# A change to a kernel

A Trainium2 kernel in Tile for eight cores. Each change is traced through the code before it is run; then its result is given, and at the end why.

## The inputs

From the reference program:

~~~python
kernel_name = 'mk_adaln_d1_jaxref_r8_78a280'
~~~

The reference program's inputs, by name, type and shape, before any split over the cores:

~~~text
L0_attn_x: bfloat16 [16, 256, 128]
L0_attn_time_decay: bfloat16 [1, 1, 128]
L0_attn_time_first: bfloat16 [1, 1, 128]
L0_attn_time_mix_k: bfloat16 [1, 1, 128]
L0_attn_time_mix_v: bfloat16 [1, 1, 128]
L0_attn_time_mix_r: bfloat16 [1, 1, 128]
L0_attn_Wk: bfloat16 [128, 128]
L0_attn_Wv: bfloat16 [128, 128]
L0_attn_Wr: bfloat16 [128, 128]
L0_attn_Wo: bfloat16 [128, 128]
L0_ffn_gate_w: bfloat16 [8, 128]
L0_ffn_w1: bfloat16 [8, 512, 128]
L0_ffn_w2: bfloat16 [8, 128, 512]
L0_ffn_w3: bfloat16 [8, 512, 128]
L0_c: bfloat16 [16, 128]
L0_wmod: bfloat16 [128, 768]
~~~

## The kernel

This version passes the check below.

~~~python
from contextlib import ExitStack
import concourse.bass as bass
from concourse.masks import make_identity
from concourse import mybir
F32 = mybir.dt.float32
BF16 = mybir.dt.bfloat16
F16 = mybir.dt.float16
U32 = mybir.dt.uint32
I32 = mybir.dt.int32
ALU = mybir.AluOpType
ACTF = mybir.ActivationFunctionType
AX = mybir.AxisListType
ET = mybir.EngineType
R8 = [list(range(8))]
EIGHT = ("core_a", "core_b", "hbm")
ORDER = """
csx vf1 vf2 st0 rsa0 dum csa csr rsb0 c2h csm c2l modm1 W128 wt0 xh0 moda vf0 W128 xt0 wa0 gt0 mc0 modm2 h0
om1 vf3 st1 wb0 rsa1 wt1 wdx wdm om2 wt2 modc rsb1 wb1 wa1 k0 g2 v0 xh1 g1 mc4 g3 wb2 wa2 gc0 xt1 sp0 dd0 fa10
vf4 h1 fe10 fa20 num fe20 r0 ea20 ea10 g4 k1 sb0 vcp0 ee20 nv0 sp1 dd1 erA0 ee10 f2v0 sa0 gs0 d1a0 d1b0 wos
erB0 fa21 ea11 d20 fa11 fe21 W1280 wot ea21 fe11 v1 f2v1 nu0 rcA0 rcB0 woc ee11 na0 sb1 gbt gt2 yT0 r1 d1a1
sa1 ee21 wo0 erA1 d1b1 gt1 erB1 gbc x20 s20 nu1 W1408 gwt r2a0 nv1 r2b0 d21 na1 rcA1 gwc xh20 rcB1 W1536 xt20
gc1 gc2 yT1 W1024 wo1 h20 A0 tab h2f0 S0 x21 gs1 gate0 A1 s21 R0L R0ma R0mb R0Ln W640 A2 S1 R0D R0Z1 S2 gs2
r2a1 R0ib R0ia R0Z2 R0E R0OH A3 R0X r2b1 W384 A4 R0K1 S3 xh21 xt21 B0 R0T1 S4 h2f1 R0K2 R0T2 h21 R0E1 R0sm
R0rs A5 B1 A6 R0OS S5 R0wt gate1 M0 S6 R1L wb_mm0 A7 wb_c0 wtp0 M1 S7 A8 wb_mm1 R1ma wr0 X01 S8 B2 wb_c1 wtd0
R1Ln P0 A9 R1mb P1 R1ib D0 R1D R1Z1 R1ia R1E A10 B3 S9 D1 R1Z2 A11 R1X X02 S10 M2 B4 D2 R1K1 R1OH A12 R1T1 M3
R1K2 R1T2 S11 C4 R1E1 S12 M4 B5 R1sm R1rs R1OS A13 X03 B6 D3 A14 D4 X05 S13 S14 A15 B7 R1wt M5 C6 wtp1 A16 D5
X04 S15 wr1 wtd1 B8 S16 B9 A17 M7 M8 M6 B10 C9 C10 A18 B11 X06 B12 D6 C11 X07 M12 S17 M10 M11 X100 D7 M9 B13
B14 S18 C13 B15 A19 X105 X111 D8 A20 X103 X115 X117 X114 D9 M15 D10 D11 M13 D12 M14 S20 S19 D13 D14 D15 A21
X101 X104 X102 B16 M16 X107 X110 yb0 A22 S21 S22 B17 B18 A23 M18 X106 C17 D16 B19 ft0 A24 B20 M17 S23 C19 M19
S24 B21 D17 A25 fo0 B22 C20 C22 X112 M21 M20 A26 D18 bc0 B23 S25 B24 B25 D19 A27 D20 M22 M23 D21 X113 D22 C25
S26 S27 D23 A28 B26 M24 yb10 S28 B27 C27 B28 ft10 M26 M25 fo10 M27 C28 A29 S29 A30 B29 X116 B30 S30 bc10 B31
A31 D24 M29 D25 D26 M28 S31 M30 M31 D27 D28 out0 D29 D30 D31 yg11 fo11 bc11 out11 out10
"""
def input_shard_spec():
    return {
        "L0_attn_x": (EIGHT, None, None),
        "L0_c": (EIGHT, None),
        "L0_ffn_w1": (EIGHT, None, None),
        "L0_ffn_w2": (EIGHT, None, None),
        "L0_ffn_w3": (EIGHT, None, None),
    }
def kernel(tc, ins, outs):
    nc = tc.nc
    V, S, G, T, SP = nc.vector, nc.scalar, nc.gpsimd, nc.tensor, nc.sync
    x_in = ins["L0_attn_x"]
    out = outs[0]
    with (
        ExitStack() as wctx,
        tc.sbuf_pool(name="const", bufs=1) as cp,
        tc.sbuf_pool(name="wts", bufs=1) as wp,
        tc.sbuf_pool(name="att", bufs=2) as ap,
        tc.sbuf_pool(name="moe", bufs=14) as mp,
        tc.psum_pool(name="ps", bufs=2) as pp,
        tc.tile_pool(name="dram", bufs=1, space=bass.MemoryType.DRAM) as dp,
        tc.manual_schedule(engines={ET.PE, ET.Activation, ET.DVE, ET.Pool, ET.SP}),
    ):
        NB = {"A": 2, "K": 2, "R": 3, "Y": 1}
        def bank(tag, dt=F32, n=512):
            return pp.tile([128, n], dt, name="ps" + tag, tag=tag, bufs=NB[tag])
        S.preload_act_table_set("natural_log_exp_and_others")
        x = cp.tile([128, 2, 2, 128], BF16, name="x")
        wl = [wp.tile([128, 512], BF16, name=f"wl{m}") for m in range(3)]
        wq = [wp.tile([128, 128], BF16, name=f"wq{m}") for m in range(4)]
        wmod = wp.tile([128, 768], BF16, name="wmod")
        cT = cp.tile([128, 2], BF16, name="cT")
        vec = [cp.tile([128, 1], BF16, name=f"vec{i}") for i in range(5)]
        gw = wp.tile([8, 128], BF16, name="gw")
        VN = ("time_mix_k", "time_mix_v", "time_mix_r", "time_decay", "time_first")
        def ld_x(q, b):
            q.dma_start(out=x[:, b], in_=x_in[b].rearrange("(p j) c -> p j c", j=2))
        def ld_vec(q, i):
            q.dma_start(out=vec[i][:], in_=ins["L0_attn_" + VN[i]].rearrange("a b c -> c (a b)"))
        def ld_up(q, m, n):
            q.dma_start(out=wl[m][:].rearrange("p (j h) -> p j h", j=4), in_=ins[n][0].rearrange("(p j) h -> p j h", j=4))
        def ld_w(q, i):
            q.dma_start(out=wq[i][:], in_=ins["L0_attn_" + ("Wk", "Wv", "Wr", "Wo")[i]][:, :])
        warm = cp.tile([128, 512], BF16, name="warm")
        V.memset(warm[:], 0.0)
        identf = cp.tile([128, 128], F32, name="identf")
        make_identity(nc, identf[:])
        ident = cp.tile([128, 128], BF16, name="ident")
        V.tensor_copy(ident[:], identf[:])
        epst = cp.tile([128, 1], F32, name="epst")
        V.memset(epst[:], 1e-5)
        wall = [wp.tile([128, 8, 512], BF16, name=f"wall{m}") for m in range(3)]
        cw = wctx.enter_context(tc.collective(replica_groups=R8, shared_outs=[wa[:] for wa in wall], sems=3, stream="w"))
        ld_x(SP, 0)
        S.dma_start(out=cT[:], in_=ins["L0_c"].rearrange("b c -> c b"))
        ld_x(SP, 1)
        ld_vec(G, 0)
        ld_w(G, 1)
        ld_w(SP, 0)
        S.dma_start(out=wmod[:], in_=ins["L0_wmod"][:, :])
        ld_w(G, 2)
        ld_up(S, 0, "L0_ffn_w1")
        ld_up(G, 1, "L0_ffn_w3")
        G.dma_start(out=wl[2][:], in_=ins["L0_ffn_w2"][0])
        ld_vec(SP, 1)
        ld_vec(SP, 2)
        ld_vec(SP, 3)
        ld_vec(SP, 4)
        SP.dma_start(out=gw[:], in_=ins["L0_ffn_gate_w"][:, :])
        ld_w(SP, 3)
        nhalf = cp.tile([128, 1], F32, name="nhalf")
        V.memset(nhalf[:], -0.5)
        c38 = cp.tile([128, 1], F32, name="c38")
        V.memset(c38[:], 38.0)
        iotai = cp.tile([128, 8], U32, name="iotai")
        G.iota(iotai[:], pattern=[[1, 8]], base=0, channel_multiplier=0)
        st_ = [{n: ap.tile([128, 257], F32, name=n) for n in ("h", "pr", "sa", "sb")} for _ in range(2)]
        for s in st_:
            for n, v in (("h", 0.0), ("pr", -1e38), ("sa", 0.0), ("sb", 0.0)):
                V.memset(s[n][:, 0:1], v)
        wps = bank("Y")
        def dummy(n, cols=512):
            for _ in range(n):
                T.matmul(wps[:, 0:cols], lhsT=warm[:, 0:128], rhs=warm[:, 0:cols], start=True, stop=True)
        mod = cp.tile([128, 6, 2], F32, name="mod")
        vecf = cp.tile([128, 5], F32, name="vecf")
        wdec = cp.tile([128, 1], F32, name="wdec")
        nu = cp.tile([128, 1], F32, name="nu")
        wA = [wp.tile([128, 128], F32, name=f"wA{i}") for i in range(3)]
        wB = [wp.tile([128, 128], F32, name=f"wB{i}") for i in range(3)]
        def w_a(i):
            wqp = OPS["wqp"]
            S.activation(wA[i][:], wqp[:, i * 128 : (i + 1) * 128], ACTF.Copy, scale=vecf[:, i : i + 1])
        def w_b(i, act):
            wqp = OPS["wqp"]
            if act:
                S.activation(wB[i][:], wqp[:, i * 128 : (i + 1) * 128], ACTF.Copy, scale=om[:, i : i + 1])
                return
            V.tensor_sub(wB[i][:], wqp[:, i * 128 : (i + 1) * 128], wA[i][:])
        def to_f32(i, eng):
            eng.tensor_copy(vecf[:, i : i + 1], vec[i][:])
        def ln_stats(b, src):
            s = st_[b]
            st = ap.tile([128, 2, 6], F32, name="st")
            mv = ap.tile([128, 2, 2], F32, name="mv")
            for j in range(2):
                V.bn_stats(st[:, j], src[:, j])
            for j in range(2):
                V.bn_aggr(mv[:, j], st[:, j])
            s["mv"] = mv
        def ln_rs_a(b, pool_pow=False):
            s = st_[b]
            s["rs"] = rs = ap.tile([128, 2], F32, name="rs")
            if pool_pow:
                G.tensor_scalar_add(rs[:], s["mv"][:, :, 1], 1e-5)
            else:
                S.activation(rs[:], s["mv"][:, :, 1], ACTF.Ln, bias=epst[:])
        def ln_rs_b(b, pool_pow=False):
            rs = st_[b]["rs"]
            if pool_pow:
                G.tensor_tensor(rs[:], rs[:], nhalf[:].to_broadcast([128, 2]), ALU.pow)
            else:
                S.activation(rs[:], rs[:], ACTF.Exp, scale=-0.5)
        def ln_nm(b):
            s = st_[b]
            nm = ap.tile([128, 2], F32, name="nm")
            V.scalar_tensor_tensor(nm[:], s["mv"][:, :, 0], -1.0, s["rs"][:], ALU.mult, ALU.mult)
            s["nm"] = nm
        def ln_xh(b, src, act):
            s = st_[b]
            dst = ap.tile([128, 2, 128], F32, name="xh")
            for j in range(2):
                if act:
                    S.activation(dst[:, j], src[:, j], ACTF.Identity, bias=s["nm"][:, j : j + 1], scale=s["rs"][:, j : j + 1])
                else:
                    V.tensor_scalar(dst[:, j], src[:, j], s["mv"][:, j, 0:1], s["rs"][:, j : j + 1], ALU.subtract, ALU.mult)
            s["xh"] = dst
        H2F_OWN = ()
        def xh_t2(b):
            s = st_[b]
            s["tf"] = bank("A")
            for j in range(2):
                T.transpose(s["tf"][:, j * 128 : (j + 1) * 128], s["xh"][:, j], identf[:])
        def xh_t(b):
            s = st_[b]
            s["tp"] = bank("A")
            for j in range(2):
                T.transpose(s["tp"][:, j * 128 : (j + 1) * 128], s["xh"][:, j], identf[:])
        woT = wp.tile([128, 2, 128], F16, name="woT")
        gg = cp.tile([128, 2, 2], F32, name="gg")
        gwT = wp.tile([128, 8], F32, name="gwT")
        wog = cp.tile([128, 2, 128], F32, name="wog")
        def wo_scale():
            for b in range(2):
                S.activation(wog[:, b], wq[3][:], ACTF.Copy, scale=gg[:, 0, b : b + 1])
        wst, wpt = {}, {}
        def gather_t(m):
            pt = bank("R", BF16, 512)
            for j in range(4):
                src = wl[m][:, j * 128 : (j + 1) * 128] if m < 2 else wl[2][:].rearrange("p (q j) -> p j q", j=4)[:, j]
                T.transpose(pt[:, j * 128 : (j + 1) * 128], src, ident[:])
            wpt[m] = pt
        def gather_c(m, act):
            wst[m] = wp.tile([128, 512], BF16, name=f"wst{m}")
            if act:
                S.copy(wst[m][:], wpt[m][:])
            else:
                V.tensor_copy(wst[m][:], wpt[m][:])
        def gather_s(m):
            inc = cw.remote_dma_broadcast_einops(wall[m][:], wst[m][:], remote_sem=cw.sems[m], repeat="R p f -> S p R f")
            cw.wait_inc(cw.sems[m], inc, acquire=[wall[m][:]])
        x2 = cp.tile([128, 2, 2, 128], F32, name="x2")
        def h_(b):
            s = st_[b]
            S.activation(s["h"][:, 1:257].rearrange("c (p j) -> c j p", j=2), s["tp"][:, 0:256].rearrange("c (j p) -> c j p", j=2),
                         ACTF.Identity, bias=mod[:, 0, b : b + 1], scale=mod[:, 1, b : b + 1])
        def proj(b, i):
            s = st_[b]
            if i == 0:
                s["k"] = bank("K")[:, 0:256]
            elif i == 1:
                s["vr"] = bank("R")
            dst = s["k"] if i == 0 else s["vr"][:, (i - 1) * 256 : i * 256]
            T.matmul(dst, lhsT=wA[i][:], rhs=s["h"][:, 1:257], start=True, stop=False)
            T.matmul(dst, lhsT=wB[i][:], rhs=s["h"][:, 0:256], start=False, stop=True)
        def att(n, dt=F32):
            return ap.tile([128, 256], dt, name=n)
        def scan_p(b):
            s = st_[b]
            V.tensor_tensor_scan(s["pr"][:, 1:257], wdec[:].to_broadcast([128, 256]), s["k"], -1e38, ALU.add, ALU.max)
        def dd(b):
            s = st_[b]
            s["d"] = att("d")
            V.tensor_sub(s["d"][:], s["k"], s["pr"][:, 0:256])
        def v_copy(b):
            s = st_[b]
            s["v"] = att("v")
            S.copy(s["v"][:], s["vr"][:, 0:256])
        def scan_b(b):
            s = st_[b]
            V.tensor_tensor_scan(s["sb"][:, 1:257], s["f1"][:], s["f2"][:], 0.0, ALU.mult, ALU.add)
        def f2v_(b, eng):
            s = st_[b]
            s["f2v"] = att("f2v")
            eng.tensor_mul(s["f2v"][:], s["f2"][:], s["v"][:] if "v" in s else s["vr"][:, 0:256])
        def scan_a(b):
            s = st_[b]
            V.tensor_tensor_scan(s["sa"][:, 1:257], s["f1"][:], s["f2v"][:], 0.0, ALU.mult, ALU.add)
        def den2(b):
            s = st_[b]
            V.scalar_tensor_tensor(s["den"][:], s["er"][:], 1.0, s["den"][:], ALU.add, ALU.mult)
        def nv_(b, eng):
            s = st_[b]
            s["nv"] = att("nv")
            eng.tensor_mul(s["nv"][:], s["e2"][:], s["v"][:] if "v" in s else s["vr"][:, 0:256])
        def num_(b, eng):
            s = st_[b]
            s["num"] = att("num")
            eng.tensor_mul(s["num"][:], s["e1"][:], s["sa"][:, 0:256])
        def num_add(b, eng):
            s = st_[b]
            eng.tensor_add(s["num"][:], s["num"][:], s["nv"][:])
        def yT_(b, eng):
            s = st_[b]
            s["yT"] = att("yT", F16)
            eng.tensor_mul(s["yT"][:], s["num"][:], s["den"][:])
        def wo_mm(b):
            s = st_[b]
            s["po"] = bank("A")
            for j in range(2):
                T.matmul(s["po"][:, j * 128 : (j + 1) * 128], lhsT=s["yT"][:].rearrange("d (p j) -> d j p", j=2)[:, j], rhs=woT[:, b], start=True, stop=True)
        def x2_(b):
            V.tensor_add(x2[:, b], st_[b]["po"][:, 0:256].rearrange("p (j c) -> p j c", j=2), x[:, b])
        def gate(b):
            s = st_[b]
            lp = bank("A")
            for j in range(2):
                T.matmul(lp[:, j * 8 : (j + 1) * 8], lhsT=s["h2f"][:, j * 128 : (j + 1) * 128], rhs=gwT[:], start=True, stop=True)
            s["lp"] = lp
        def route_ops(b):
            s = st_[b]
            sh = [128, 2, 2, 8]
            L, Ln, m8 = (ap.tile([128, 2, 8], F32, name=n) for n in ("L", "Ln", "m8"))
            i8 = ap.tile([128, 2, 8], U32, name="i8")
            D, Z, OH, E, K = (ap.tile(sh, F32, name=n) for n in ("D", "Z", "OH", "E", "K"))
            sm = ap.tile([128, 2, 2], F32, name="sm")
            wt = ap.tile([128, 2, 8], BF16, name="wt")
            s["wt"] = wt
            Lb = L[:].unsqueeze(2).to_broadcast(sh)
            Mb = m8[:, :, 0:2].unsqueeze(3).to_broadcast(sh)
            return {
                "L": lambda: V.tensor_copy(L[:], s["lp"][:, 0:16].rearrange("p (j e) -> p j e", j=2)),
                "ma": lambda: V.max(m8[:, 0], L[:, 0]),
                "mb": lambda: V.max(m8[:, 1], L[:, 1]),
                "D": lambda: V.tensor_sub(D[:], Lb, Mb),
                "E": lambda: V.tensor_scalar(E[:], D[:], 0.0, 0.5, ALU.min, ALU.mult),
                "X": lambda: S.activation(E[:], E[:], ACTF.Tanh),
                "ia": lambda: V.max_index(i8[:, 0], m8[:, 0], L[:, 0]),
                "ib": lambda: V.max_index(i8[:, 1], m8[:, 1], L[:, 1]),
                "Ln": lambda: V.tensor_scalar_mul(Ln[:], L[:], -1.0),
                "Z1": lambda: V.tensor_tensor(Z[:], Ln[:].unsqueeze(2).to_broadcast(sh), Mb, ALU.max),
                "OH": lambda: V.tensor_tensor(OH[:], iotai[:].unsqueeze(1).unsqueeze(1).to_broadcast(sh),
                                              i8[:, :, 0:2].unsqueeze(3).to_broadcast(sh), ALU.is_equal),
                "Z2": lambda: V.scalar_tensor_tensor(Z[:], D[:], 50.0, Z[:], ALU.mult, ALU.add),
                "K1": lambda: V.tensor_scalar(K[:], Z[:], 0.0, None, ALU.is_ge),
                "K2": lambda: V.scalar_tensor_tensor(K[:, :, 1], OH[:, :, 0], 0.0, K[:, :, 1], ALU.is_equal, ALU.mult),
                "T1": lambda: V.tensor_scalar(D[:], E[:], -0.5, 0.5, ALU.mult, ALU.add),
                "T2": lambda: V.reciprocal(D[:], D[:]),
                "E1": lambda: V.scalar_tensor_tensor(E[:], D[:], -1.0, K[:], ALU.add, ALU.mult),
                "sm": lambda: V.reduce_sum(sm[:], E[:], axis=AX.X),
                "rs": lambda: V.reciprocal(sm[:], sm[:]),
                "OS": lambda: V.tensor_tensor(OH[:], OH[:], sm[:].unsqueeze(3).to_broadcast(sh), ALU.mult),
                "wt": lambda: V.tensor_add(wt[:], OH[:, :, 0], OH[:, :, 1]),
            }
        o = cp.tile([128, 2, 2, 128], BF16, name="o")
        og = [wp.tile([128, 8, 256], BF16, name="og0")]
        oh = [wp.tile([64, 8, 256], BF16, name=f"oh{h}") for h in range(2)]
        wtB = [cp.tile([128, 8, 256], BF16, name=f"wtB{b}") for b in range(2)]
        POOL_MULT = (6, 10, 11, 19, 28)
        DVE_XE = ('X00', 'X01', 'X04', 'X06', 'X101', 'X102', 'X104', 'X107', 'X110', 'X112', 'X113')
        NPE = 2
        ACT_WB, ACT_GC = (1, 2), (0,)
        NPOST = 1
        wbs = {}
        def route_mm(i):
            wbs[i] = wb = bank("A")
            for e in range(2):
                for j in range(2):
                    T.matmul(wb[:, e * 256 + j * 128 : e * 256 + (j + 1) * 128],
                             lhsT=st_[0]["wt"][:, j, 2 * i + e : 2 * i + e + 1].to_broadcast([128, 128]), rhs=ident[:], start=True, stop=True)
        def route_c(i):
            S.copy(wtB[0][:, 2 * i : 2 * i + 2], wbs[i][:].rearrange("p (e t) -> p e t", e=2))
        wrs = [ap.tile([8, 256], BF16, name="wr") for _ in range(2)]
        def dram_t(b):
            wbs["t", b] = bank("A", BF16, 512)
            for j in range(2):
                T.transpose(wbs["t", b][0:8, j * 128 : (j + 1) * 128], st_[b]["wt"][:, j], ident[:])
        def dram_c(b):
            V.tensor_copy(wrs[b][:], wbs["t", b][0:8, 0:256])
        def dram_d(b):
            e0 = 2 * NPE if b == 0 else 0
            wd = dp.tile([8, 256], BF16, name=f"wd{b}")
            SP.dma_start(out=wd[e0:8], in_=wrs[b][e0:8])
            SP.dma_start(out=wtB[b][:, e0:8], in_=wd[e0:8].unsqueeze(0).to_broadcast([128, 8 - e0, 256]))
        yacc = {}
        xes = {}
        hsq = {}
        pbs = {}
        sls = {}
        pas = {}
        def tok(t, h):
            return t[:].rearrange("c (j p) -> c j p", j=2)[:, :, h * 64 : (h + 1) * 64]
        def up(tag, w, rhs, e, q, half):
            ps = bank(tag)
            for k in range(4 if half else 2):
                fc = k if half else 2 * q + k
                n = 128 if half else 256
                dst = ps[:, k * n : (k + 1) * n]
                if half:
                    dst = dst.rearrange("f (j p) -> f j p", j=2)
                T.matmul(dst, lhsT=wall[w][:, e, fc * 128 : (fc + 1) * 128], rhs=rhs, start=True, stop=True)
            return ps
        def up_a1(b, e, q):
            h2 = st_[b]["h2"]
            pas[b, e, q] = up("K", 0, tok(h2, q) if b else h2[:], e, q, b)
        def up_a2(b, e, q):
            sl = mp.tile([128, 512], BF16, name="sl")
            S.activation(sl[:], pas[b, e, q][:], ACTF.Silu)
            sls[b, e, q] = sl
        def xe_(b, e, eng):
            xe = mp.tile([128, 256], BF16, name="xe")
            eng.tensor_mul(xe[:], wtB[b][:, e], st_[b]["h2"][:])
            xes[b, e] = xe
        def xe_half(e, h, eng):
            xe = mp.tile([128, 2, 64], BF16, name="xeh", bufs=16)
            eng.tensor_mul(xe[:], wtB[1][:, e].rearrange("c (j p) -> c j p", j=2)[:, :, h * 64 : (h + 1) * 64], tok(st_[1]["h2"], h))
            xes[1, e, h] = xe
        def up_b(b, e, q):
            if b:
                rhs = xes[1, e, q][:]
            else:
                rhs = (st_[0]["h2"] if e < NPOST else xes[0, e])[:]
            pbs[b, e, q] = up("R", 1, rhs, e, q, b)
        def mult(b, e, q, eng):
            pb, sl = pbs[b, e, q], sls[b, e, q]
            hh = mp.tile([128, 512], BF16, name="hh")
            eng.tensor_mul(hh[:], pb[:], sl[:])
            hsq[b, e, q] = hh
        def b_copy(b, e, q):
            bs = mp.tile([128, 512], BF16, name="bs")
            S.copy(bs[:], pbs[b, e, q][:])
            pbs[b, e, q] = bs
        def post_scale(b, e, q):
            hh = hsq[b, e, q]
            h3 = mp.tile([128, 512], BF16, name="h3")
            V.tensor_mul(h3[:].rearrange("p (k t) -> p k t", k=2), hh[:].rearrange("p (k t) -> p k t", k=2),
                         wtB[b][:, e].unsqueeze(1).to_broadcast([128, 2, 256]))
            hsq[b, e, q] = h3
        def down(b, e, q):
            if (e, q) == (0, 0):
                yacc[b] = bank("Y")[:, 0:256]
            for k in range(4 if b else 2):
                fc = k if b else 2 * q + k
                n = 128 if b else 256
                if b and q:
                    T.matmul(yacc[1][:, 128:256], lhsT=hsq[b, e, q][:, k * n : (k + 1) * n],
                             rhs=wall[2][:, e, fc * 128 : (fc + 1) * 128], start=e == 0 and fc == 0, stop=e == 7 and fc == 3)
                    continue
                T.matmul(yacc[b][:, q * 128 : (q + 1) * 128] if b else yacc[b], lhsT=wall[2][:, e, fc * 128 : (fc + 1) * 128],
                         rhs=hsq[b, e, q][:, k * n : (k + 1) * n], start=e == 0 and fc == 0, stop=e == 7 and fc == 3)
        def half_y(h):
            yb = mp.tile([128, 128], BF16, name="ybh")
            S.activation(yb[:], yacc[1][:, h * 128 : (h + 1) * 128], ACTF.Copy, scale=gg[:, 1, 1:2])
            OPS["ybh", h] = yb
        def half_t(h):
            OPS["fph", h] = fp = bank("A", BF16, 512)
            for j in range(2):
                T.transpose(fp[h * 64 : (h + 1) * 64, j * 128 : (j + 1) * 128], OPS["ybh", h][:, j * 64 : (j + 1) * 64], ident[:])
        def half_o(h):
            r = slice(h * 64, (h + 1) * 64)
            V.tensor_add(o[r, 1], OPS["fph", h][r, 0:256].rearrange("p (j c) -> p j c", j=2), x2[r, 1])
        gbB = cp.tile([128, 128], F32, name="gbB")
        def gb_t():
            OPS["gbp"] = gbp = bank("A")
            T.matmul(gbp[:, 0:128], lhsT=gg[:, 1, 1:2].to_broadcast([128, 128]), rhs=identf[:], start=True, stop=True)
        def last_g():
            V.tensor_mul(yacc[1][:, 128:256], yacc[1][:, 128:256], gbB[:])
        def last_o():
            for j in range(2):
                V.tensor_add(o[64:128, 1, j], yacc[1][j * 64 : (j + 1) * 64, 128:256], x2[64:128, 1, j])
        def half_s(h):
            co = OPS["co"]
            inc = co.remote_dma_broadcast_einops(oh[h][:], o[h * 64 : (h + 1) * 64, 1].rearrange("p j c -> p (j c)"), remote_sem=co.sems[h], repeat="R p f -> S p R f")
            co.wait_inc(co.sems[h], inc, acquire=[oh[h][:]])
        def half_out(h):
            SP.dma_start(out=out.rearrange("(r b) (p j) c -> b p r (j c)", b=2, j=2)[1][h * 64 : (h + 1) * 64], in_=oh[h][:])
        def finish1(b):
            yb = mp.tile([128, 256], BF16, name="yb")
            S.activation(yb[:], yacc[b], ACTF.Copy, scale=gg[:, 1, b : b + 1])
            st_[b]["yb"] = yb
        def finish_t(b):
            yb = st_[b]["yb"]
            st_[b]["fp"] = fp = bank("A", BF16, 512)
            for j in range(2):
                T.transpose(fp[:, j * 128 : (j + 1) * 128], yb[:, j * 128 : (j + 1) * 128], ident[:])
        def finish_o(b):
            V.tensor_add(o[:, b], st_[b]["fp"][:, 0:256].rearrange("p (j c) -> p j c", j=2), x2[:, b])
        def finish_s(b):
            with tc.collective(replica_groups=R8, shared_outs=[og[b][:]], sems=1, stream=f"o{b}") as cc:
                inc = cc.remote_dma_broadcast_einops(og[b][:], o[:, b].rearrange("p j c -> p (j c)"), remote_sem=cc.sems[0], repeat="R p f -> S p R f")
                cc.wait_inc(cc.sems[0], inc, acquire=[og[b][:]])
        def finish_out(b):
            SP.dma_start(out=out.rearrange("(r b) (p j) c -> b p r (j c)", b=2, j=2)[b], in_=og[b][:])
        nw = cp.tile([128, 1], F32, name="nw")
        om = cp.tile([128, 3], F32, name="om")
        cs = cp.tile([128, 2], F32, name="cs")
        rc = cp.tile([128, 2], F32, name="rc")
        cs2 = cp.tile([128, 2, 2], BF16, name="cs2")
        gsg = cp.tile([128, 2, 2], F32, name="gsg")
        graw = mod[:, 2:6:3]
        OPS = {}
        def mod_mm(r):
            if r[0] == 0:
                OPS["modp"] = bank("K")[:, 0:12].rearrange("p (i b) -> p i b", i=6)
            modp = OPS["modp"]
            for i in r:
                for hl in range(2):
                    T.matmul(modp[:, i], lhsT=wmod[:, i * 128 : (i + 1) * 128], rhs=cs2[:, hl], start=hl == 0, stop=hl == 1)
        def wd_neg():
            G.tensor_copy(nw[:], wdec[:])
            G.tensor_scalar_mul(wdec[:], wdec[:], -1.0)
        def act_exp(t, scale=1.0):
            S.activation(t[:], t[:], ACTF.Exp, scale=scale)
        def wo_t1():
            OPS["wop"] = wop = bank("A")
            for b in range(2):
                T.transpose(wop[:, b * 128 : (b + 1) * 128], wog[:, b], identf[:])
        def gw_t1():
            OPS["gwp"] = gwp = bank("A", BF16, 512)
            T.transpose(gwp[:, 0:8], gw[:], ident[0:8, 0:8])
        def wqp_t(i):
            if i == 0:
                OPS["wqp"] = bank("A", BF16, 512)
            T.transpose(OPS["wqp"][:, i * 128 : (i + 1) * 128], wq[i][:], ident[:])
        OPS.update({
            "dum": lambda: (dummy(7), dummy(1, 256)),
            "csx": lambda: S.activation(cs[:], cT[:], ACTF.Exp, scale=-1.0),
            "csa": lambda: V.tensor_scalar_add(cs[:], cs[:], 1.0),
            "csr": lambda: V.reciprocal(rc[:], cs[:]),
            "csm": lambda: V.tensor_mul(cs[:], rc[:], cT[:]),
            "c2h": lambda: V.tensor_mul(cs2[:, 0], rc[:], cT[:]),
            "c2l": lambda: V.tensor_sub(cs2[:, 1], cs[:], cs2[:, 0]),
            "modm1": lambda: mod_mm(range(2)),
            "modm2": lambda: mod_mm(range(2, 6)),
            "mc0": lambda: V.tensor_copy(mod[:, 0], OPS["modp"][:, 0]),
            "moda": lambda: V.tensor_scalar_add(mod[:, 1], OPS["modp"][:, 1], 1.0),
            "modc": lambda: V.tensor_copy(mod[:, 2:6], OPS["modp"][:, 2:6]),
            "mc4": lambda: V.tensor_scalar_add(mod[:, 4], mod[:, 4], 1.0),
            "wdx": lambda: S.activation(wdec[:], vecf[:, 3:4], ACTF.Exp),
            "wdm": wd_neg,
            "num": lambda: G.tensor_scalar_mul(nu[:], vecf[:, 4:5], -1.0),
            "g1": lambda: V.tensor_scalar(gsg[:], graw, 0.0, 2.0, ALU.is_ge, ALU.mult),
            "g2": lambda: V.tensor_scalar(gg[:], graw, 0.25, None, ALU.max),
            "g3": lambda: V.scalar_tensor_tensor(gg[:], graw, -1.0, gg[:], ALU.mult, ALU.max),
            "g4": lambda: V.scalar_tensor_tensor(gg[:], gsg[:], -1.0, gg[:], ALU.add, ALU.mult),
            "wos": wo_scale,
            "wot": wo_t1,
            "woc": lambda: S.copy(woT[:], OPS["wop"][:, 0:256].rearrange("p (b c) -> p b c", b=2)),
            "gbt": gb_t,
            "gbc": lambda: S.copy(gbB[:], OPS["gbp"][:, 0:128]),
            "gwt": gw_t1,
            "gwc": lambda: S.copy(gwT[:], OPS["gwp"][:, 0:8]),
            "tab": lambda: S.preload_act_table_set("silu_and_others"),
        })
        for i in range(5):
            OPS[f"vf{i}"] = lambda i=i: to_f32(i, V if i == 0 else G)
        for i in range(3):
            OPS[f"wt{i}"] = lambda i=i: wqp_t(i)
            OPS[f"wa{i}"] = lambda i=i: w_a(i)
            OPS[f"wb{i}"] = lambda i=i: w_b(i, i in ACT_WB)
            OPS[f"om{i}"] = lambda i=i: G.tensor_scalar(om[:, i : i + 1], vecf[:, i : i + 1], -1.0, 1.0, ALU.mult, ALU.add)
            OPS[f"gt{i}"] = lambda i=i: gather_t(i)
            OPS[f"gc{i}"] = lambda i=i: gather_c(i, i in ACT_GC)
            OPS[f"gs{i}"] = lambda i=i: gather_s(i)
        steps = [(0, e, q) for e in range(8) for q in range(2)] + [(1, e, h) for h in range(2) for e in range(8)]
        def batch_ops(b):
            s = st_[b]
            def new(k, dt=F32):
                s[k] = att(k, dt)
                return s[k]
            e_f2v, e_nv, e_nu, e_na, e_d1, e_yT = (
                (G, V, G, G, G, V) if b == 0 else (V, V, G, G, G, V)
            )
            act_xh1, act_ea, act_xh2, pool_r2, exp_rt, act_fa, dve_rc, act_h2f = ((False, False, False, False, False, False, False, False) if b == 0 else (False, False, False, True, False, True, False, True))
            r = {
                "st": lambda: ln_stats(b, x[:, b]),
                "rsa": lambda: ln_rs_a(b),
                "rsb": lambda: ln_rs_b(b),
                "nm": lambda: ln_nm(b),
                "xh": lambda: ln_xh(b, x[:, b], act_xh1),
                "xt": lambda: xh_t(b),
                "h": lambda: h_(b),
                "k": lambda: proj(b, 0),
                "v": lambda: proj(b, 1),
                "r": lambda: proj(b, 2),
                "sp": lambda: scan_p(b),
                "dd": lambda: dd(b),
                "fa1": (lambda: S.activation(new("f1")[:], s["d"][:], ACTF.Relu, bias=nw[:])) if act_fa else lambda: V.tensor_scalar(new("f1")[:], s["d"][:], wdec[:], 0.0, ALU.subtract, ALU.max),
                "fa2": (lambda: S.activation(new("f2")[:], s["d"][:], ACTF.Relu, bias=wdec[:], scale=-1.0)) if act_fa else lambda: V.tensor_scalar(new("f2")[:], s["d"][:], wdec[:], 0.0, ALU.subtract, ALU.min),
                "fe1": lambda: act_exp(s["f1"], -1.0),
                "fe2": lambda: act_exp(s["f2"], -1.0 if act_fa else 1.0),
                "ee1": lambda: act_exp(s["e1"], -1.0),
                "ee2": lambda: act_exp(s["e2"], -1.0 if act_ea else 1.0),
                "erA": lambda: S.activation(new("er")[:], s["vr"][:, 256:512], ACTF.Relu, bias=c38[:]),
                "erB": lambda: S.activation(s["er"][:], s["er"][:], ACTF.Exp, scale=-1.0, bias=c38[:]),
                "vcp": lambda: v_copy(b),
                "sb": lambda: scan_b(b),
                "f2v": lambda: f2v_(b, e_f2v),
                "sa": lambda: scan_a(b),
                "nv": lambda: nv_(b, e_nv),
                "nu": lambda: num_(b, e_nu),
                "na": lambda: num_add(b, e_na),
                "d1a": lambda: e_d1.tensor_mul(new("den")[:], s["e1"][:], s["sb"][:, 0:256]),
                "d1b": lambda: e_d1.tensor_add(s["den"][:], s["den"][:], s["e2"][:]),
                "d2": lambda: den2(b),
                "rcA": lambda: S.activation(s["den"][:], s["den"][:], ACTF.Ln),
                "rcB": (lambda: V.reciprocal(s["den"][:], s["den"][:])) if dve_rc else lambda: act_exp(s["den"], -1.0),
                "yT": lambda: yT_(b, e_yT),
                "wo": lambda: wo_mm(b),
                "x2": lambda: x2_(b),
                "s2": lambda: ln_stats(b, x2[:, b]),
                "r2a": lambda: ln_rs_a(b, pool_r2),
                "r2b": lambda: ln_rs_b(b, pool_r2),
                "nm2": lambda: ln_nm(b),
                "xh2": lambda: ln_xh(b, x2[:, b], act_xh2),
                "xt2": lambda: xh_t(b),
                "xu": lambda: xh_t2(b),
                "h2": lambda: S.activation(ht("h2", BF16)[:], s["tp"][:, 0:256], ACTF.Identity, bias=mod[:, 3, b : b + 1], scale=mod[:, 4, b : b + 1]),
                "h2f": (lambda: S.activation(ht("h2f", F32)[:], s["tf" if b in H2F_OWN else "tp"][:, 0:256], ACTF.Identity, bias=mod[:, 3, b : b + 1], scale=mod[:, 4, b : b + 1])) if act_h2f else lambda: V.tensor_scalar(ht("h2f", F32)[:], s["tf" if b in H2F_OWN else "tp"][:, 0:256], mod[:, 4, b : b + 1], mod[:, 3, b : b + 1], ALU.mult, ALU.add),
                "gate": lambda: gate(b),
                "yb": lambda: finish1(b),
                "ft": lambda: finish_t(b),
                "fo": lambda: finish_o(b),
                "bc": lambda: finish_s(b),
                "out": lambda: finish_out(b),
            }
            def ht(n, dt):
                s[n] = ap.tile([128, 256], dt, name=n)
                return s[n]
            if act_ea:
                r["ea1"] = lambda: S.activation(new("e1")[:], s["d"][:], ACTF.Relu, bias=vecf[:, 4:5])
                r["ea2"] = lambda: S.activation(new("e2")[:], s["d"][:], ACTF.Relu, bias=nu[:], scale=-1.0)
            else:
                r["ea1"] = lambda: V.tensor_scalar(new("e1")[:], s["d"][:], vecf[:, 4:5], 0.0, ALU.add, ALU.max)
                r["ea2"] = lambda: V.tensor_scalar(new("e2")[:], s["d"][:], vecf[:, 4:5], 0.0, ALU.add, ALU.min)
            for k, f in r.items():
                OPS[f"{k}{b}"] = f
            for k, f in route_ops(b).items():
                OPS[f"R{b}{k}"] = f
            for e in range(8 * (b == 0)):
                OPS[f"X{b}{e}"] = lambda e=e: xe_(b, e, V if f"X{b}{e}" in DVE_XE else G)
        for b in range(2):
            batch_ops(b)
        for n, t in enumerate(steps):
            OPS[f"A{n}"] = lambda t=t: up_a1(*t)
            OPS[f"S{n}"] = lambda t=t: up_a2(*t)
            OPS[f"B{n}"] = lambda t=t: up_b(*t)
            OPS[f"C{n}"] = lambda t=t: b_copy(*t)
            OPS[f"M{n}"] = lambda t=t, n=n: mult(*t, G if n in POOL_MULT else V)
            OPS[f"P{n}"] = lambda t=t: post_scale(*t)
            OPS[f"D{n}"] = lambda t=t: down(*t)
        for i in range(NPE):
            OPS[f"wb_mm{i}"] = lambda i=i: route_mm(i)
            OPS[f"wb_c{i}"] = lambda i=i: route_c(i)
        for b in range(2):
            OPS[f"wtp{b}"] = lambda b=b: dram_t(b)
            OPS[f"wr{b}"] = lambda b=b: dram_c(b)
            OPS[f"wtd{b}"] = lambda b=b: dram_d(b)
        for h in range(2):
            OPS[f"yb1{h}"] = lambda h=h: half_y(h)
            OPS[f"ft1{h}"] = lambda h=h: half_t(h)
            OPS[f"fo1{h}"] = lambda h=h: half_o(h)
            OPS[f"bc1{h}"] = lambda h=h: half_s(h)
            OPS[f"out1{h}"] = lambda h=h: half_out(h)
            for e in range(8):
                OPS[f"X1{h}{e}"] = lambda h=h, e=e: xe_half(e, h, V if f"X1{h}{e}" in DVE_XE else G)
        OPS["yg11"] = last_g
        OPS["fo11"] = last_o
        for name in ORDER.split():
            if name[0] == "W":
                dummy(int(name[1:]) // 128, 128)
                continue
            if name == "bc0":
                wctx.close()
            OPS[name]()
            if name == "bc0":
                co = wctx.enter_context(tc.collective(replica_groups=R8, shared_outs=[t[:] for t in oh], sems=2, stream="oh"))
                OPS["co"] = co
        wctx.close()
~~~

## The check

Each version is built for the chip and then run in the instruction-level simulator with its race detector on. The run must end, and the outputs must be finite and agree with the reference within bounds. A version can fail by a data race, a semaphore race, a deadlock, NaN or inf, wrong values, a read of memory that it has not written, or a refusal by the build. The simulator fills memory that was never written with NaN and refuses most reads of bytes that still belong to an earlier tile. Tile gives a tile its slot at its first write; tiles of one tag take their slots in the order in which the code first writes them, while other ready work may be reordered; a deadlock over slots is found when the kernel is built. The race detector takes semaphore waits and drains, with what follows from them, as order. Queue order serves between TensorE's matmuls and transposes, except in the row-tile case below; on another engine it does not order a compute instruction's write after an earlier compute instruction's read, whatever the distance. It also counts as data races, when nothing orders them, two engines on one PSUM bank and 32-partition quadrant, reads included; two matmuls from different row tiles of one tiling mode into one bank and quadrant; and two Pool instructions in which different Q7 cores both read or both write the same 16 partitions, the cores being counted from each operand's start partition. A wait on an engine's compute instruction covers its earlier compute instructions. Most reads of SBUF or PSUM bytes last written under another tensor's name are refused, padding included.

## Change 1, to the kernel above

~~~diff
--- before.py
+++ after.py
@@ -14,22 +14,22 @@
 R8 = [list(range(8))]
 EIGHT = ("core_a", "core_b", "hbm")
 ORDER = """
-csx vf1 vf2 st0 rsa0 dum csa csr rsb0 c2h csm c2l modm1 W128 wt0 xh0 moda vf0 W128 xt0 wa0 gt0 mc0 modm2 h0
-om1 vf3 st1 wb0 rsa1 wt1 wdx wdm om2 wt2 modc rsb1 wb1 wa1 k0 g2 v0 xh1 g1 mc4 g3 wb2 wa2 gc0 xt1 sp0 dd0 fa10
-vf4 h1 fe10 fa20 num fe20 r0 ea20 ea10 g4 k1 sb0 vcp0 ee20 nv0 sp1 dd1 erA0 ee10 f2v0 sa0 gs0 d1a0 d1b0 wos
-erB0 fa21 ea11 d20 fa11 fe21 W1280 wot ea21 fe11 v1 f2v1 nu0 rcA0 rcB0 woc ee11 na0 sb1 gbt gt2 yT0 r1 d1a1
-sa1 ee21 wo0 erA1 d1b1 gt1 erB1 gbc x20 s20 nu1 W1408 gwt r2a0 nv1 r2b0 d21 na1 rcA1 gwc xh20 rcB1 W1536 xt20
-gc1 gc2 yT1 W1024 wo1 h20 A0 tab h2f0 S0 x21 gs1 gate0 A1 s21 R0L R0ma R0mb R0Ln W640 A2 S1 R0D R0Z1 S2 gs2
-r2a1 R0ib R0ia R0Z2 R0E R0OH A3 R0X r2b1 W384 A4 R0K1 S3 xh21 xt21 B0 R0T1 S4 h2f1 R0K2 R0T2 h21 R0E1 R0sm
-R0rs A5 B1 A6 R0OS S5 R0wt gate1 M0 S6 R1L wb_mm0 A7 wb_c0 wtp0 M1 S7 A8 wb_mm1 R1ma wr0 X01 S8 B2 wb_c1 wtd0
-R1Ln P0 A9 R1mb P1 R1ib D0 R1D R1Z1 R1ia R1E A10 B3 S9 D1 R1Z2 A11 R1X X02 S10 M2 B4 D2 R1K1 R1OH A12 R1T1 M3
-R1K2 R1T2 S11 C4 R1E1 S12 M4 B5 R1sm R1rs R1OS A13 X03 B6 D3 A14 D4 X05 S13 S14 A15 B7 R1wt M5 C6 wtp1 A16 D5
-X04 S15 wr1 wtd1 B8 S16 B9 A17 M7 M8 M6 B10 C9 C10 A18 B11 X06 B12 D6 C11 X07 M12 S17 M10 M11 X100 D7 M9 B13
-B14 S18 C13 B15 A19 X105 X111 D8 A20 X103 X115 X117 X114 D9 M15 D10 D11 M13 D12 M14 S20 S19 D13 D14 D15 A21
-X101 X104 X102 B16 M16 X107 X110 yb0 A22 S21 S22 B17 B18 A23 M18 X106 C17 D16 B19 ft0 A24 B20 M17 S23 C19 M19
-S24 B21 D17 A25 fo0 B22 C20 C22 X112 M21 M20 A26 D18 bc0 B23 S25 B24 B25 D19 A27 D20 M22 M23 D21 X113 D22 C25
-S26 S27 D23 A28 B26 M24 yb10 S28 B27 C27 B28 ft10 M26 M25 fo10 M27 C28 A29 S29 A30 B29 X116 B30 S30 bc10 B31
-A31 D24 M29 D25 D26 M28 S31 M30 M31 D27 D28 out0 D29 D30 D31 yg11 fo11 bc11 out11 out10
+dum csx st0 vf2 vf3 rsa0 rsb0 vf1 csa csr c2h csm c2l modm1 W128 wt0 xh0 moda mc0 W128 xt0 modm2 gt0 om2 vf0
+wa0 h0 st1 rsa1 wdx wb0 wt1 wt2 modc vf4 om1 wdm rsb1 xh1 g2 g1 wb2 wb1 k0 wa1 gc0 gwt xt1 h1 gwc sp0 g3 dd0
+wa2 fa20 v0 vcp0 fe20 fa10 k1 g4 ea10 ea20 r0 fe10 ee10 ee20 wos erA0 sb0 sp1 nv0 gt1 f2v0 erB0 d1a0 wot d1b0
+v1 dd1 sa0 ea21 d20 gs0 mc4 ea11 nu0 fa21 fa11 fe21 fe11 rcA0 rcB0 woc ee11 f2v1 ee21 W1408 r1 sb1 na0 yT0 wo0
+sa1 x20 s20 erA1 gc1 d1a1 d1b1 erB1 r2a0 r2b0 nv1 gs1 d21 W1280 gt2 xh20 gbt nu1 na1 gbc rcA1 rcB1 gc2 W1280
+xt20 xu0 h20 yT1 W768 wo1 h2f0 A0 x21 tab gate0 A1 s21 S0 S1 R0L R0mb R0ma A2 R0Ln R0ib W384 A3 R0D S2 R0Z1
+R0ia R0E R0Z2 r2a1 R0OH A4 A5 R0K1 B0 r2b1 gs2 xh21 R0X R0T1 R0K2 R0T2 M0 R0E1 xt21 R0sm S3 R0rs S4 A6 B1 R0OS
+h2f1 gate1 R1L A7 h21 S5 R0wt R1mb S6 R1ma M1 R1Ln R1ib R1ia wb_mm0 wtp0 A8 A9 R1Z1 R1D wr0 S7 wb_c0 S8 X01
+A10 S9 wb_mm1 wb_c1 B2 P0 R1Z2 B3 R1E P1 R1X M2 D0 X02 A11 X03 S10 S11 D1 R1T1 A12 D2 R1K1 R1OH R1T2 B4 A13
+S12 R1K2 wtd0 M3 R1E1 A14 R1sm R1rs C4 R1OS S13 S14 A15 B5 R1wt D3 B6 wtp1 A16 M5 X05 wr1 M4 A17 wtd1 B7 S15
+X04 C6 A18 M7 D4 B8 S16 S17 D5 B9 A19 M8 M6 A20 B10 X06 S18 C9 D6 S19 B11 A21 D7 C11 M10 S21 X07 M9 B12 D8 M12
+M11 B13 S20 C13 D9 D10 M13 X100 B14 A22 B15 X101 C14 M15 A23 D11 D12 B16 A24 D13 X115 M14 X107 X103 S22 B17
+X114 X110 X102 S23 C16 M17 X105 M16 D14 B18 D15 S24 X104 A25 X117 B19 X106 X113 C18 A26 B20 yb0 C19 D16 ft0
+C20 B21 C21 A27 B22 D17 M19 M18 fo0 D18 M20 C22 X116 X111 M21 S26 B23 D19 M22 S27 S25 X112 bc0 M23 B24 M24 D20
+D21 D22 B25 D23 B26 A28 M26 C25 A29 yb10 B27 ft10 B28 D24 S28 A30 S29 C28 M27 B29 M28 M25 A31 fo10 S30 D25 B30
+S31 D26 M29 B31 D27 D28 bc10 out0 D29 M30 D30 M31 D31 num yg11 fo11 bc11 out11 out10
 """
 def input_shard_spec():
     return {
@@ -54,7 +54,7 @@
         tc.tile_pool(name="dram", bufs=1, space=bass.MemoryType.DRAM) as dp,
         tc.manual_schedule(engines={ET.PE, ET.Activation, ET.DVE, ET.Pool, ET.SP}),
     ):
-        NB = {"A": 2, "K": 2, "R": 3, "Y": 1}
+        NB = {"A": 2, "K": 3, "R": 2, "Y": 1}
         def bank(tag, dt=F32, n=512):
             return pp.tile([128, n], dt, name="ps" + tag, tag=tag, bufs=NB[tag])
         S.preload_act_table_set("natural_log_exp_and_others")
@@ -168,7 +168,7 @@
                 else:
                     V.tensor_scalar(dst[:, j], src[:, j], s["mv"][:, j, 0:1], s["rs"][:, j : j + 1], ALU.subtract, ALU.mult)
             s["xh"] = dst
-        H2F_OWN = ()
+        H2F_OWN = (0,)
         def xh_t2(b):
             s = st_[b]
             s["tf"] = bank("A")
@@ -309,10 +309,10 @@
         og = [wp.tile([128, 8, 256], BF16, name="og0")]
         oh = [wp.tile([64, 8, 256], BF16, name=f"oh{h}") for h in range(2)]
         wtB = [cp.tile([128, 8, 256], BF16, name=f"wtB{b}") for b in range(2)]
-        POOL_MULT = (6, 10, 11, 19, 28)
-        DVE_XE = ('X00', 'X01', 'X04', 'X06', 'X101', 'X102', 'X104', 'X107', 'X110', 'X112', 'X113')
+        POOL_MULT = (9, 20, 28)
+        DVE_XE = ('X00', 'X01', 'X04', 'X06', 'X07', 'X100', 'X103', 'X107', 'X115', 'X117')
         NPE = 2
-        ACT_WB, ACT_GC = (1, 2), (0,)
+        ACT_WB, ACT_GC = (1, 2), (0, 1)
         NPOST = 1
         wbs = {}
         def route_mm(i):
~~~

### Trace

1. The diff, in order.
 - ORDER: the whole emission list is rewritten. It touches the issue order of every engine and the first-write order of the PSUM tags A, K, R and Y. `xu0` is new, `num` moves near the end, `gwt`/`gwc` move ahead of `h1`, and `C` entries change.
 - `NB`: K goes 2 to 3 and R goes 3 to 2; A stays 2, Y stays 1.
 - `H2F_OWN = (0,)`: `h2f0` reads `s["tf"]`, a second tag-A bank, instead of `s["tp"]`.
 - `POOL_MULT` becomes (9, 20, 28), and `DVE_XE` is a new split of Vector and Pool for the `X` ops.
 - `ACT_GC` becomes (0, 1), so `gather_c(1)` moves to ScalarE.

2. PSUM space. 2 + 3 + 2 + 1 = 8 banks. The Trainium skill's PSUM page gives 8 banks of 2 KiB per partition, and each `bank` tile takes one. The total fits exactly.

3. `H2F_OWN`. Is `tf` written before `h2f0` reads it? `xu0` runs `xh_t2(0)`, which sets `s["tf"] = bank("A")` and transposes both halves of `s["xh"]`; the list has `xt20 xu0 h20 yT1 W768 wo1 h2f0`. At `xu0` tag A holds `tp` and `tf`, two banks. `wo1` needs a third tile, and `h20` on ScalarE frees `tp`. `h20` needs only `xt20` and `mod`, both earlier. `h2f0` then frees `tf` for `gate0`. This place closes.

4. `POOL_MULT`. GpSimd cannot read PSUM, so each Pool multiply needs its `b_copy` first. For n = 9 the list has `B9 A19 M8 M6 A20 B10 X06 S18 C9` before `M9`; for 20, `C20` precedes `M20`; for 28, `C28` precedes `M28`. `b_copy` replaces `pbs` by the SBUF tile `bs`, so all three operands are legal.

5. `num` near the end. Who reads `nu`? Only the `act_ea` form of `ea2` does, through `bias=nu[:]`. In `batch_ops` the second flag is `False` for both batches, so nothing reads it. A late write there is harmless.

6. Producers of the early values. `wa0` needs `vf0` and `wt0`: both precede. `wb2` and `wb1` use `om2` and `om1`, emitted after `vf2` and `vf1`. `h0` needs `moda` and `mc0`, both after `modm1`. `modm2` writes columns of the same K bank after those two reads. `g2 g1 g3 g4` keep their order, and `mc4` changes only row 4, which `graw` (rows 2 and 5) leaves out. `fa20` needs `wdm`, earlier. `X02` and `X03` come before `wtd0`, but `wtd0` writes only experts 4 to 7 (`e0 = 2 * NPE`), and `wb_c1` wrote 2 and 3.

7. Tag R with 2 banks. First writes run `gt0`, `v0`, `gt1`, `v1`, `gt2`. `gc0` frees the first before `gt1`. `v1` needs `vr` of batch 0 freed: `vcp0` and `erA0` are its readers, because `f2v0` and `nv0` take `s["v"]`, and both come earlier in the list. `gc1` stands before `gt2`. No cycle appears here.

8. Tag K with 3 banks. `modp` is released by `modc`; `k0` and `k1` follow, read by `sp0`/`dd0` and `sp1`/`dd1`. `A0` starts later. No cycle.

9. Tag A with 2 banks, at the start. First writes in order:
 - A1: `wt0`, `OPS["wqp"] = bank("A", BF16, 512)`. Its readers are `wa0`, `wb0`, `wb1`, `wb2`, `wa1` and `wa2`.
 - A2: `xt0`, the `tp` of batch 0, read by `h0` alone.
 - A3: `gwt`, `gwp = bank("A", BF16, 512)`, read by `gwc` alone.
 - A4: `xt1`, the `tp` of batch 1, read by `h1` alone.

10. Do A3 and A4 find slots? The printed stretch is `wb2 wb1 k0 wa1 gc0 gwt xt1 h1 gwc sp0 g3 dd0 wa2`. At `gwt`, `h0` is long past, so A2's bank goes to A3. At `xt1`, A1 is still held, because `wa2` reads `wqp[:, 256:384]` and has not been issued. A3 is held until `gwc`. Both banks are taken, so A4's first write must wait for `gwc` or for `wa2`.

11. On which engine do those releases stand? `w_a` is `S.activation(...)`, `gwc` is `S.copy(gwT[:], OPS["gwp"][:, 0:8])`, and `h_` is `S.activation(s["h"][:, 1:257]..., s["tp"]...)`. All three are ScalarE. The ScalarE sequence is `wb2`, `wb1`, `wa1`, `gc0`, `h1`, `gwc`, `wa2`. The Trainium skill's TensorE page states that ScalarE is strict FIFO, with no reordering. `h1` therefore blocks `gwc` and `wa2` until `xt1` has written.

12. The circle: `xt1` waits for a tag-A bank; the bank is released by `gwc` or `wa2`; both stand behind `h1`; `h1` waits for `xt1`. Could the scheduler move `gwc` ahead of `h1`? The kernel opens `tc.manual_schedule(engines={ET.PE, ET.Activation, ET.DVE, ET.Pool, ET.SP})`, which names ScalarE, so the emitted order is its order. Could `xt1` avoid the wait by going before `gwt`? Tiles of one tag are first written in code order, and `gwt` comes first; A1 would stay held anyway.

13. Contrast with the old list: `wb2 wa2 gc0 xt1` had every `wqp` reader issued before `xt1`, and `gwt` came far later, after `x20`. At most two tag-A tiles were live there, so the limit of 2 was met; the new list asks for three.

14. Weighing. PSUM space, Pool operands, `nu`, `tf` and tag R close. The tag-A circle of step 12 depends on no timing: it follows from the printed order and `bufs=2`, and would be met when slots are assigned in the build, ahead of any race or value check. The remaining doubt is whether `manual_schedule` allows `gwc` to overtake. A deadlock is forecast.

Verdict before the run: it deadlocks (chance of passing: 8 in 100).

### Result

The version deadlocked.

~~~text
concourse.bass_interp.DeadlockException: Deadlock detected!
Tile psA_332 (needed by I-333, InstMatmult from kernel.py::181) is waiting for a slot of tag 'A' of pool 'ps' (bufs=2); all of that tag's slots are held by psA_271, psA_330.
If the tiles on a line above must be live at the same time, raise bufs= for their tag or give some of them another tag.
Core 0, ins I-334, InstMatmult from kernel.py::181 deadlocked waiting for instruction I-333, InstMatmult from kernel.py::181 to start in instruction I-334
Core 0, ins I-335, InstActivation from kernel.py::208 deadlocked waiting for instruction I-333, InstMatmult from kernel.py::181 to complete in instruction I-335
Core 0, ins I-335, InstActivation from kernel.py::208 deadlocked waiting for instruction I-334, InstMatmult from kernel.py::181 to complete in instruction I-335
Core 0, ins I-336, InstTensorCopy from kernel.py::505 deadlocked waiting for instruction I-335, InstActivation from kernel.py::208 to start in instruction I-336
Core 0, ins I-341, InstActivation from kernel.py::126 deadlocked waiting for instruction I-336, InstTensorCopy from kernel.py::505 to start in instruction I-341
Core 0, ins I-345, InstMatmult from kernel.py::217 deadlocked waiting for instruction I-334, InstMatmult from kernel.py::181 to start in instruction I-345
Core 0, ins I-346, InstMatmult from kernel.py::218 deadlocked waiting for instruction I-345, InstMatmult from kernel.py::217 to start in instruction I-346
Core 0, ins I-348, InstTensorCopy from kernel.py::231 deadlocked waiting for instruction I-346, InstMatmult from kernel.py::218 to complete in instruction I-348
Core 0, ins I-348, InstTensorCopy from kernel.py::231 deadlocked waiting for instruction I-341, InstActivation from kernel.py::126 to start in instruction I-348
Core 0, ins I-349, InstActivation from kernel.py::466 deadlocked waiting for instruction I-348, InstTensorCopy from /op
~~~

## Trying a fix

Step 12 found this circle. I-333 is the first transpose of `xt1`, asking for psA_332; psA_271 is `wqp` and psA_330 is `gwp`. I-335 is `h1`, I-336 `gwc` and I-341 `wa2`. The repair must put one release before `xt1`; `gwc` beside `gwt` shortens the newly inserted tile's life.

~~~diff
--- before.py
+++ after.py
@@ -16,5 +16,5 @@
 ORDER = """
 dum csx st0 vf2 vf3 rsa0 rsb0 vf1 csa csr c2h csm c2l modm1 W128 wt0 xh0 moda mc0 W128 xt0 modm2 gt0 om2 vf0
-wa0 h0 st1 rsa1 wdx wb0 wt1 wt2 modc vf4 om1 wdm rsb1 xh1 g2 g1 wb2 wb1 k0 wa1 gc0 gwt xt1 h1 gwc sp0 g3 dd0
+wa0 h0 st1 rsa1 wdx wb0 wt1 wt2 modc vf4 om1 wdm rsb1 xh1 g2 g1 wb2 wb1 k0 wa1 gc0 gwt gwc xt1 h1 sp0 g3 dd0
 wa2 fa20 v0 vcp0 fe20 fa10 k1 g4 ea10 ea20 r0 fe10 ee10 ee20 wos erA0 sb0 sp1 nv0 gt1 f2v0 erB0 d1a0 wot d1b0
 v1 dd1 sa0 ea21 d20 gs0 mc4 ea11 nu0 fa21 fa11 fe21 fe11 rcA0 rcB0 woc ee11 f2v1 ee21 W1408 r1 sb1 na0 yT0 wo0
~~~

`gwc` needs only `gwt`, so it can free `gwp` before `xt1`; `wqp` and batch 1's `tp` then fill tag A's two slots until `h1` and `wa2`, both before `wot`. Walking the later first writes finds at most two tiles live in A, three in K, two in R and one in Y. No PSUM space is added. The remaining risk is a hidden race or value fault in the reordered list, which the deadlock would have masked; a pass is likely. Chance of passing: 90 in 100.

The patched version passed the check.

The pass confirms that `gwc` ahead of `xt1` cures the slot deadlock and that no later fault was hidden behind it; the patched version was not run on a chip. "must put one release before `xt1`" is too strict: moving `gwt` behind `h1` would also do. In the patched list `xt1` waits for `gwc` to free a slot, and `h1` queues behind `gwc`. The rest of the change stays.

## Why change 1 failed

The deciding rule comes from the code and the message: `tc.manual_schedule` lists `ET.Activation`, and the message shows `gwc` waiting for `h1` to start and `wa2` waiting for `gwc` to start, so a release queued behind the reader of the waiting tile cannot come first. The first kernel was protected because `wb2 wa2 gc0 xt1` had every `wqp` reader ahead of `xt1`, with `gwt` only after `x20`.

On a chip. The build stops while the instructions are being ordered, so no program exists and nothing reaches a chip.

The trace in hindsight. Steps 9 to 12 decided it, and the message confirms the holders and the ring.

Step 1 has two false statements. It says that the rewrite touches every engine's issue order and the first-write order of tags A, K, R and Y. Tags K (`modm1`, `k0`, `k1`, `A0` to `A31`) and Y (`dum`, `D0`, `D16`) keep their first-write order, and the DMAs that `ORDER` puts on SP (`wtd0`, `wtd1`, `out0`, `out11`, `out10`) keep theirs; only A and R change among the tags. The other is "`gwt`/`gwc` move ahead of `h1`". Only `gwt` does; the list reads `gwt xt1 h1 gwc`. Step 11 uses the right order, and the ring depends on it.

Step 12's closing clause, that A1 would stay held anyway, is true but no obstacle: with `xt1` ahead of `gwt`, A2's bank, freed by `h0`, would have served it. Step 14's doubt whether `gwc` may overtake is settled by the message. The patched version moves `gwc` alone, so its pass also bears out the settings closed in steps 2, 3 and 4: the 8 banks, `H2F_OWN = (0,)` and `POOL_MULT`. The trace named no second fault, and the run showed none.

To carry over. When a manual order is rewritten, walk each tag's tiles in first-write order and place each tile's last access on its engine's queue. When all slots of a tag are held, at least one must be freed by accesses that do not wait, through a queue or through data, for the tile that needs the slot.
